# A change to a kernel

A Trainium2 kernel in raw Bass. Each change is traced through the code before it is run; then its result is given, and at the end why.

## The inputs

From the reference program:

~~~python
kernel_name = 'mk_flamingo_gated_d1_seqx_r4_5069a5'
~~~

The reference program's inputs, by name, type and shape:

~~~text
x: float32 [8, 512, 256]
ctx_1024: float32 [8, 512, 256]
g_xattn: float32 [1]
g_ffn: float32 [1]
L0_xattn_Wq: float32 [256, 256]
L0_xattn_Wkv: float32 [32, 256]
L0_xattn_Wc: float32 [256, 256]
L0_ffn_gate_w: float32 [256, 8]
L0_ffn_w1: float32 [8, 256, 1024]
L0_ffn_b1: float32 [8, 1024]
L0_ffn_w2: float32 [8, 1024, 256]
L0_ffn_b2: float32 [8, 256]
~~~

## The kernel

This version passes the check below. Parts that the changes do not touch are left out, as marked.

~~~python
from contextlib import ExitStack
import concourse.bass as bass
from concourse import mybir
P = 128
B, L, D = 8, 512, 256
H = 16
DH = D // H
E, F = 8, 1024
LT, KT, FC = L // P, D // P, F // P
V1 = DH + 1
VW = 32
QUAD = 4
# ... lines 13 to 18 left out
SLOT_TILES = 2
SLOTS = SLOT_TILES * P
TILE = 2 * P
N_TILES = (2 * B * L + E * (TILE - 1)) // TILE
QUEUE = B * L + TILE
DUMMY = E * QUEUE
ROW = D + 4
NO_TOKEN = 65536.0
W_EACH = 2 * (KT * F + FC * D)
TWO_ONES = 1.0019569396972656
F32, BF16, I32, U32 = (mybir.dt.float32, mybir.dt.bfloat16, mybir.dt.int32, mybir.dt.uint32)
# ... lines 30 to 32 left out
AX = mybir.AxisListType
class Chain:
    def __init__(self, engine, sem):
        self.engine, self.sem, self.n = engine, sem, 0
    def step(self, instruction):
        instruction.then_inc(self.sem, 1)
        self.n += 1
    def settle(self):
        self.engine.wait_ge(self.sem, self.n)
    def then(self, instruction):
        self.step(instruction)
        self.settle()
    def restart(self):
        self.settle()
        self.engine.sem_clear(self.sem)
        self.n = 0
# ... lines 49 to 56 left out
        self.sp = f
# ... lines 58 to 67 left out
class AttendSemaphores:
    def __init__(self, sem, nt):
        def of(name):
            return sem(f"{name}_{nt}")
# ... lines 72 to 81 left out
        self.prob_lo_dve = of("prob_lo_dve")
        self.prob_lo_pool = of("prob_lo_pool")
        self.pv_done = of("pv_done")
        self.heads_ready = of("heads_ready")
        self.heads_turned = of("heads_turned")
        self.heads_t_ready = of("heads_t_ready")
        self.y_ready = of("y_ready")
        self.x1_ready = of("x1_ready")
        self.x1_stored = of("x1_stored")
        self.moments_ready = of("moments_ready")
        self.std2_ready = of("std2_ready")
        self.rows_ready = of("rows_ready")
        self.rows_turned = of("rows_turned")
        self.rows_t_ready = of("rows_t_ready")
        self.gate_ready = of("gate_ready")
        self.gap_ready = of("gap_ready")
        self.ratio_ready = of("ratio_ready")
        self.either_ready = of("either_ready")
# ... lines 100 to 109 stand in the diff
    k.w1, k.b1_t, k.w2, k.b2, k.out = w1, b1_t, w2, b2, out
    k.q_split = nc.dram_tensor("q_split", (B, 2, D, L), BF16, kind="Internal").ap()
    k.keys = nc.dram_tensor("keys", (B, STACK, L), BF16, kind="Internal").ap()
    k.values = nc.dram_tensor("values", (B, P, LT * 2 * V1), BF16, kind="Internal").ap()
    k.queue = nc.dram_tensor("queue", (DUMMY + TILE, ROW), F32, kind="Internal").ap()
    k.out_rows = out.rearrange("b l d -> (b l) d")
    k.x_tiles = x.rearrange("b (t p) d -> b p t d", p=P)
    with ExitStack() as whole:
        def sem(name):
            return whole.enter_context(nc.semaphore(name))
        def sb(stack, name, shape, dtype=F32):
            return stack.enter_context(nc.sbuf_tensor(name, shape, dtype))
        def ps(stack, name, shape, dtype=F32):
            return stack.enter_context(nc.psum_tensor(name, shape, dtype))
        k.w_split = sb(whole, "w_split", [P, E, W_EACH], BF16)
# ... lines 125 to 127 left out
        k.n_chosen = sb(whole, "n_chosen", [P, B])
        k.wide = sb(whole, "wide", [1, 1], I32)
        k.ident = sb(whole, "ident", [P, P])
# ... lines 131 to 143 stand in the diff
        general_attend(nc, k, sem, sb, ps, general[1])
        experts(nc, k, sem, sb, ps, general)
def flow(nc, k, sem, sb, ps):
    with ExitStack() as own:
        wq_sb = sb(own, "wq_sb", [P, KT, D])
# ... lines 149 to 153 left out
        x_in = sb(own, "x_in", [P, LT, D])
        turned = sb(own, "turned", [P, KT, L])
        ctx_sb = sb(own, "ctx_sb", [P, KT, L])
# ... lines 157 to 163 stand in the diff
        key_cols = sb(own, "key_cols", [P, LT, STACK], BF16)
# ... lines 165 to 171 left out
        k_st = sb(own, "k_st", [STACK, 3, SLOTS], BF16)
# ... lines 173 to 180 left out
        heads = sb(own, "heads", [P, LT, D])
# ... lines 182 to 193 left out
        slot_f, slot = sb(own, "slot_f", [P, LT, 2]), sb(own, "slot", [P, LT, 2], I32)
# ... lines 195 to 207 left out
        ps_k = ps_e[0][0:STACK, 0:SLOTS]
# ... lines 209 to 216 stand in the diff
        moments_ready, std_ready, rstd_ready = sem("moments_ready"), sem("std_ready"), sem("rstd_ready")
# ... lines 218 to 236 left out
        STEPS = QUAD * QUAD * SLOT_TILES
# ... lines 238 to 250 left out
        DVE_SPLIT_MAX, DVE_COPY_MAX, DVE_CHOOSE, DVE_SHARES, DVE_QUEUE = 25, 27, 24, 27, 28
# ... lines 252 to 258 stand in the diff
            before_it = sum(len(W_AT.get(q, W_TWO if 0 <= q < B else ())) for q in range(-2, p))
            return [before_it + i for i, a in enumerate(at) if a + late == step]
        N_PIECES = 4 * E
        def w_piece(i):
# ... lines 263 to 269 left out
            return hi, lo, stage.rearrange("p (t d) -> p t d", d=D)
# ... lines 271 to 279 left out
        def lagging(p, step, lag, every):
            at = p * STEPS + step - lag
# ... lines 282 to 286 left out
        def _(sp):
            sp.dma_start(x_in[:], k.x_tiles[0]).then_inc(x_loaded, 16)
# ... lines 289 to 291 left out
            sp.dma_start(k.tanh_g[:], k.g[0:1, :].to_broadcast([P, 2])).then_inc(consts_loaded, 16)
# ... lines 293 to 305 left out
            def load_x(b):
                sp.wait_ge(xn_turned, b)
                sp.dma_start(x_in[:], k.x_tiles[b]).then_inc(x_loaded, 16)
# ... lines 309 to 336 left out
                sp.dma_start(q_st[m % 3][ROW_MAX:STACK], max_t[:]).then_inc(max_stored, 16)
# ... lines 338 to 343 stand in the diff
                    load_x(p + 3)
# ... lines 345 to 354 left out
                for i in pieces(p, step, 3):
# ... lines 356 to 361 stand in the diff
            chain = Chain(pool, pool_steps)
# ... lines 363 to 366 left out
            g.memset(key_add[:], 0.0)
# ... lines 368 to 373 stand in the diff
            for square in (k.ident, k.ident_bf):
                g.affine_select(out=square[:], in_=square[:], compare_op=ALU.not_equal, fill=1.0, base=0,
                                pattern=[[-1, P]], channel_multiplier=1)
            g.affine_select(out=k.before[:], in_=k.ones_bf[:], compare_op=ALU.is_gt, fill=0.0, base=0,
                            pattern=[[1, P]], channel_multiplier=-1)
            g.affine_select(out=key_mul[:], in_=key_mul[:], compare_op=ALU.not_equal, fill=FAR, base=-ROW_PAD,
                            pattern=[[0, 1]], channel_multiplier=1)
            g.affine_select(out=key_add[:], in_=key_add[:], compare_op=ALU.not_equal, fill=-FAR, base=-ROW_PAD,
                            pattern=[[0, 1]], channel_multiplier=1).then_inc(pool_ready, 1)
# ... lines 383 to 385 left out
            def query_lo(s):
                pool.wait_ge(q_hi, s + 1)
                g.tensor_tensor(q_hl[:, :, 1, :], q_t[:], q_hl[:, :, 0, :], ALU.subtract).then_inc(q_lo, 1)
            def scatter(e):
                pool.wait_ge(slots_ready, e + 1)
                chain.then(g.tensor_tensor(slot_taken[:], slot_f[:], k.ones_f[:, 0:LT, None].to_broadcast([P, LT, 2]),
                                           ALU.mult))
                chain.then(g.tensor_copy(slot[:], slot_taken[:]))
                for t in range(LT):
                    for c in range(2):
                        pool.indirect_dma_start(k.queue[:], bass.IndirectOffsetOnAxis(ap=slot[:, t, c:c + 1], axis=0),
                                                rows[:, t, :], None).then_inc(scattered, 16)
            for p, step in each_step():
# ... lines 399 to 403 left out
                for i in pieces(p, step, 1):
                    pool.wait_ge(w_hi, i + 1)
# ... lines 406 to 411 stand in the diff
            act.wait_ge(consts_loaded, 16 * 5)
# ... lines 413 to 516 left out
        @block.vector
        def _(dve):
# ... lines 519 to 524 stand in the diff
            v.memset(k.w_split[0:ROW_MAX, 5, :].bitcast(F32), TWO_ONES).then_inc(cleared, 1)
            chain.then(v.memset(key_cols[:, :, ROW_PAD:STACK], 0.0))
# ... lines 527 to 531 left out
            def keys_values(s):
# ... lines 533 to 539 left out
                chain.step(v.tensor_tensor(key_cols[:, :, 2 * DH:3 * DH], kv[:, :, 0:DH], key_cols[:, :, 0:DH],
                                           ALU.subtract))
            def best_key(s, t, bank):
# ... lines 543 to 547 left out
                v.tensor_scalar(chosen[:, t, :], column[:], best[:, t:t + 1], None, ALU.is_equal).then_inc(chosen_ready, 1)
# ... lines 549 to 557 left out
            def places(s):
# ... lines 559 to 567 left out
                v.tensor_tensor(value_cols[:, :, V1:2 * V1], value_f[:], value_cols[:, :, 0:V1],
                                ALU.subtract).then_inc(place_ready, 1)
# ... lines 570 to 573 left out
            def take_max(m, tile, bank):
                t, pair = tile // (H // 2), tile % (H // 2)
                dve.wait_ge(logits_b_ready, MAX_TILES * m + tile + 1)
                v.tensor_reduce(row_max[:, t, 2 * pair:2 * pair + 2], bank.rearrange("p (h r) -> p h r", h=2),
                                AX.X, ALU.max).then_inc(max_taken, 1)
            def split_max(m):
# ... lines 580 to 583 left out
                v.scalar_tensor_tensor(out=max_split[:, :, 1, :], in0=row_max[:], scalar=-1.0, in1=max_split[:, :, 0, :],
                                       op0=ALU.mult, op1=ALU.subtract).then_inc(max_ready, 1)
# ... lines 586 to 590 left out
            def take_heads(b, group):
# ... lines 592 to 595 left out
                v.tensor_tensor(heads[:, :, group * QUAD * DH:(group + 1) * QUAD * DH].rearrange("p t (h c) -> p h t c", h=QUAD),
                                ps_heads[:, :, :, 0:DH], inverse[:].to_broadcast([P, QUAD, LT, DH]),
                                ALU.mult).then_inc(heads_ready, 1)
# ... lines 599 to 622 left out
            def inverse_deviation(p):
# ... lines 624 to 626 left out
                v.scalar_tensor_tensor(out=shift[:, lo:hi, :], in0=moments[:, lo:hi, :, 0], scalar=-1.0,
                                       in1=rstd[:, lo:hi, :], op0=ALU.mult, op1=ALU.mult).then_inc(rstd_ready, 1)
            def choose(e):
# ... lines 630 to 639 left out
                v.tensor_tensor(gap[:], top[:, :, 1], top[:, :, 0], ALU.subtract).then_inc(gap_ready, 1)
# ... lines 641 to 645 left out
                v.tensor_tensor(either[:], is_choice[:, :, 0, :], is_choice[:, :, 1, :], ALU.add).then_inc(either_ready, 1)
# ... lines 647 to 655 left out
            def queue_slots(e):
# ... lines 657 to 665 left out
                v.tensor_reduce(slot_f[:], is_choice[:], AX.X, ALU.add).then_inc(slots_ready, 1)
                dve.wait_ge(slots_ready, e + 1)
            n_d = 0
            for p, step in each_step():
# ... lines 670 to 697 left out
                    queue_slots(e)
# ... lines 699 to 705 stand in the diff
            bank_d, bank_a, bank_e = ([Bank(), Bank()] for _ in range(3))
# ... lines 707 to 718 left out
            def turn_x(s):
                pe.wait_ge(xn_ready, s + 1)
                wait_banks_e()
                turn(x_in, xn_turned)
# ... lines 723 to 900 left out
def general_select(nc, k, sem, sb, ps, block):
    with ExitStack() as own:
# ... lines 903 to 913 left out
        chosen = sb(own, "all_chosen", [P, LT, L], BF16)
        place = sb(own, "all_place", [P, LT, L], BF16)
# ... lines 916 to 937 left out
        ps_v = ps_m[:, 144:144 + LT * 2 * V1].rearrange("p (t c) -> p t c", t=LT)
# ... lines 939 to 945 stand in the diff
        q_ready, q_copied, q_hi, q_lo = sem("all_q_ready"), sem("all_q_copied"), sem("all_q_hi"), sem("all_q_lo")
# ... lines 947 to 951 left out
        def over_batches(engine, ahead, body):
# ... lines 953 to 955 left out
            with engine.Fori(1, B // 2 - 1) as j:
# ... lines 957 to 961 left out
        def _(sp):
# ... lines 963 to 969 left out
            def store_packed(i):
                sp.dma_start(k.keys[bass.ds(i, 1)].rearrange("a c r -> (a c) r"), key_out[:]).then_inc(kv_stored, 16)
                sp.dma_start(k.values[bass.ds(i, 1)].rearrange("a p c -> (a p) c"), value_out[:]).then_inc(kv_stored, 16)
            def batch(i, s, after, two_after):
# ... lines 974 to 985 left out
                if two_after:
                    sp.wait_ge(xn_ready, i + 1)
                    sp.dma_start(x_sb[s][:], k.x_tiles[bass.ds(two_on, 1)].rearrange("a p t d -> p (a t) d")
# ... lines 989 to 1001 left out
        def _(pool):
            chain = Chain(pool, pool_steps)
            g = nc.gpsimd
            g.memset(eps[:], EPS)
# ... lines 1006 to 1011 stand in the diff
                            pattern=[[0, 1]], channel_multiplier=1).then_inc(pool_ready, 1)
# ... lines 1013 to 1056 left out
        def _(dve):
# ... lines 1058 to 1082 left out
            def query_lo(i, s):
                dve.wait_ge(q_hi, KT * (i + 1))
                v.tensor_tensor(q_hl[:, :, 1, :], q_t[s][:], q_hl[:, :, 0, :], ALU.subtract).then_inc(q_lo, 1)
            def one_hot(i, t):
                dve.wait_ge(scores_read, LT * i + t + 1)
                chain.then(v.tensor_copy(best[:, t:t + 1], top8_at[:, t, 0:1]))
                v.tensor_scalar(chosen[:, t, :], column[:], best[:, t:t + 1], None, ALU.is_equal).then_inc(chosen_ready, 1)
            def body(i, s, more):
# ... lines 1091 to 1123 left out
                v.tensor_tensor(value_cols[:, :, V1:2 * V1], value_f[:], value_cols[:, :, 0:V1],
                                ALU.subtract).then_inc(place_ready, 1)
# ... lines 1126 to 1128 left out
                chain.step(v.tensor_copy(k.n_chosen[:, bass.ds(i, 1)], offset[:, LT:LT + 1]))
# ... lines 1130 to 1138 left out
            with dve.Fori(1, B // 2 - 1) as j:
                i_loads[0] = j + 1
                body(2 * j, 0, True)
                i_loads[0] = j + 2
# ... lines 1143 to 1149 stand in the diff
            pe.wait_ge(pool_ready, 1)
            pe.wait_ge(consts_loaded, 16 * 2)
# ... lines 1152 to 1221 left out
def general_attend(nc, k, sem, sb, ps, block):
    with ExitStack() as own:
# ... lines 1224 to 1273 left out
        MAX_FIRST, MAX_HEADS, DVE_SPLIT_MAX, PE_TURN_MAX, DVE_COPY_MAX = 2, 11, 12, 13, 13
# ... lines 1275 to 1282 left out
        def max_tiles(h, nt, half):
            units, _, tiles = sizes(nt)
            each = -(-tiles // (MAX_HEADS * units))
# ... lines 1286 to 1289 left out
        def split_probs(engine, ops, m, b, h, half, units, heads_of, done):
# ... lines 1291 to 1294 left out
            engine.wait_ge(m.prob_hi_ready, u + 1)
            if not (isinstance(b, int) and b == 0 and n < 4):
                engine.wait_ge(m.pv_done, u - 3)
            ops.tensor_tensor(prob_lo[n % 4][:], prob[n % 2][:], prob_hi[n % 4][:], ALU.subtract).then_inc(done, 1)
# ... lines 1299 to 1302 left out
        def sync_program(sp, nt, m, q_loaded, v_loaded):
            def load_queries(b, s):
# ... lines 1305 to 1308 left out
                sp.dma_start(k_st[s][:], k.keys[bass.ds(b, 1)].rearrange("a c r -> (a c) r")).then_inc(q_loaded[s], 16)
# ... lines 1310 to 1322 left out
            def store(e):
                sp.wait_ge(m.x1_ready, e + 1)
                sp.dma_start(k.out[bass.ds(e, 1)].rearrange("a (t p) d -> p (a t) d", p=P), x1).then_inc(m.x1_stored, 16)
            def reload(e):
                sp.wait_ge(m.scattered, 16 * 2 * LT * e)
                sp.dma_start(x1, k.x_tiles[bass.ds(e, 1)].rearrange("a p t d -> p (a t) d")).then_inc(m.x_again, 16)
# ... lines 1329 to 1352 left out
            after_all()
# ... lines 1354 to 1360 stand in the diff
                       allow_small_or_imprecise_dtypes=True).then_inc(m.constants2, 1)
            def scatter(e, some):
                if 0 in some:
                    pool.wait_ge(m.slots_ready, e + 1)
                    chain.then(g.tensor_tensor(slot_taken[:], slot_f[:], k.ones_f[:, 0:LT, None].to_broadcast([P, LT, 2]),
                                               ALU.mult))
                    chain.then(g.tensor_copy(slot[:], slot_taken[:]))
                for t, c in ((n // 2, n % 2) for n in some):
                    pool.indirect_dma_start(k.queue[:], bass.IndirectOffsetOnAxis(ap=slot[:, t, c:c + 1], axis=0),
                                            rows[:, t, :], None).then_inc(m.scattered, 16)
            def body(b, s, more, after):
                chain.restart()
# ... lines 1373 to 1376 left out
                        scatter(b - 1, POOL_SCATTER[h])
# ... lines 1378 to 1383 stand in the diff
            a = nc.scalar
# ... lines 1385 to 1423 left out
            over_batches(act, before_all, body, after_all)
# ... lines 1425 to 1431 stand in the diff
                dve.wait_ge(m.logits_b_ready, tiles * b + tile + 1)
                v.tensor_reduce(row_max[:, t, group * per_tile:(group + 1) * per_tile],
                                ps_b[tile % 2][:].rearrange("p (h r) -> p h r", h=per_tile),
                                AX.X, ALU.max).then_inc(m.max_taken, 1)
            def split_max(b):
# ... lines 1437 to 1439 left out
                chain.then(v.tensor_scalar(max_split[:, :, 0, :], row_max[:], -1.0, None, ALU.mult))
                v.scalar_tensor_tensor(out=max_split[:, :, 1, :], in0=row_max[:], scalar=-1.0, in1=max_split[:, :, 0, :],
                                       op0=ALU.mult, op1=ALU.subtract).then_inc(m.max_ready, 1)
# ... lines 1443 to 1447 left out
            def take_heads(b, group):
# ... lines 1449 to 1453 left out
                v.tensor_tensor(heads[:, :, group * 4 * DH:(group + 1) * 4 * DH].rearrange("p t (h c) -> p h t c", h=4),
                                sums[:, :, :, 0:DH], inverse[:].to_broadcast([P, 4, LT, DH]),
                                ALU.mult).then_inc(m.heads_ready, 1)
# ... lines 1457 to 1465 left out
            def stages(e, h):
# ... lines 1467 to 1489 left out
                if h == DVE_CHOOSE:
# ... lines 1491 to 1498 left out
                    v.tensor_tensor(gap[:], top[:, :, 1], top[:, :, 0], ALU.subtract).then_inc(m.gap_ready, 1)
# ... lines 1500 to 1504 left out
                    v.tensor_tensor(either[:], is_choice[:, :, 0, :], is_choice[:, :, 1, :], ALU.add).then_inc(m.either_ready, 1)
# ... lines 1506 to 1513 left out
                if h == DVE_PLACE:
# ... lines 1515 to 1523 left out
                    v.tensor_reduce(slot_f[:], is_choice[:], AX.X, ALU.add).then_inc(m.slots_ready, 1)
                    dve.wait_ge(m.slots_ready, e + 1)
            def body(b, s, more, after):
# ... lines 1527 to 1542 left out
                chain.then(v.tensor_scalar(token[:], token[:], float(L), None, ALU.add))
                chain.restart()
            def after_all():
# ... lines 1546 to 1552 stand in the diff
            t_ = nc.tensor
            first_of = lambda b: isinstance(b, int) and b == 0
# ... lines 1555 to 1578 left out
            def weighted(b, s, n, own_loads):
# ... lines 1580 to 1586 left out
                for t in range(LT):
                    at = (i * LT + t) * V1
# ... lines 1589 to 1675 left out
        block.vector(lambda dve: vector_program(dve, nt, m, q_loaded, v_loaded))
# ... lines 1677 to 1695 stand in the diff
        tails = sb(own, "tails", [P, N_TILES, 2, 4])
        weight = sb(own, "weight", [P, N_TILES, 2])
        part_a, part_b = sb(own, "part_a", [P, 2]), sb(own, "part_b", [P, 2])
        bias = [sb(own, f"bias{s}", [P, FC]) for s in range(2)]
        x_hi = [sb(own, f"x_hi{s}", [P, KT, TILE], BF16) for s in range(2)]
        x_lo = [sb(own, f"x_lo{s}", [P, KT, TILE], BF16) for s in range(2)]
        hidden = [sb(own, f"hidden{s}", [P, FC, TILE]) for s in range(2)]
        h_hi = [h[:].bitcast(BF16).rearrange("p f (t two) -> p f t two", two=2)[:, :, :, 1] for h in hidden]
        h_lo = [sb(own, f"h_lo{s}", [P, FC, TILE], BF16) for s in range(2)]
        y = [sb(own, f"y{s}", [P, 2, D]) for s in range(2)]
        token_f, token_at = sb(own, "token_f", [P, 2]), sb(own, "token_at", [P, 2], I32)
# ... lines 1707 to 1722 stand in the diff
                engine.drain().then_inc(select_met, 1)
                engine.wait_ge(select_met, 5)
# ... lines 1725 to 1730 stand in the diff
            body(1, 0, 1, True, True)
            with engine.Fori(1, (N_TILES - 3) // 2) as j:
                body(2 * j, j, 0, True, True)
                body(2 * j + 1, j, 1, True, True)
            for i in range(2 * ((N_TILES - 3) // 2), N_TILES):
                body(i, i // 2, i % 2, i + 1 < N_TILES, i + 2 < N_TILES)
# ... lines 1737 to 1756 stand in the diff
                    sp.wait_ge(x_turned, i + 1)
# ... lines 1758 to 1763 left out
        def _(pool):
# ... lines 1765 to 1774 stand in the diff
                pool.wait_ge(y_weighted, i + 1)
                chain.then(g.tensor_tensor(token_f[:], tails[:, bass.ds(i, 1), :, 3].rearrange("p a s -> p (a s)"),
                                           k.ones_f[:, 0:2], ALU.mult))
                chain.then(g.tensor_copy(token_at[:], token_f[:]))
                for t in range(2):
                    pool.indirect_dma_start(k.out_rows, bass.IndirectOffsetOnAxis(ap=token_at[:, t:t + 1], axis=0),
                                            y[s][:, t, :], None, bounds_check=B * L - 1, oob_is_err=False,
                                            compute_op=ALU.add).then_inc(added, 16)
                chain.restart()
            over_tiles(pool, body)
            pool.wait_ge(added, 32 * N_TILES)
        @block.scalar
        def _(act):
            in_general(act, general[0].act, general[1].act)
            a = nc.scalar
            def split_x(i, s):
                act.wait_ge(x_turned, i + 1)
                a.copy(x_hi[s][:], ps_x[:]).then_inc(x_hi_ready, 1)
            def body(i, half, s, more, two_more):
# ... lines 1794 to 1797 left out
                for n in range(PAIRS):
                    act.wait_ge(h_ready, PAIRS * i + n + 1)
                    for c in range(2):
                        f = 2 * n + c
                        last = a.activation(hidden[s][:, f, :], ps_h[n][:, c, :], ACT.Gelu, bias=bias[s][:, f:f + 1])
                    last.then_inc(gelu_done, 1)
            split_x(0, 0)
# ... lines 1805 to 1844 stand in the diff
                tail = tails[:, bass.ds(i, 1)].rearrange("p a s c -> p (a s) c")
# ... lines 1846 to 1852 stand in the diff
                                                  op0=ALU.not_equal, op1=ALU.mult))
                chain.step(v.tensor_tensor(weight[:, bass.ds(i, 1), :].rearrange("p a s -> p (a s)"), part_a[:], part_b[:], ALU.add))
                dve.wait_ge(x_hi_ready, i + 1)
                v.tensor_tensor(x_lo[s][:], ps_x[:], x_hi[s][:], ALU.subtract).then_inc(x_lo_ready, 1)
            def finish(i, s):
                dve.wait_ge(y_summed, i + 1)
                if not first(i, 2):
                    dve.wait_ge(added, 32 * (i - 1))
                e = load_expert(dve, i)
                b2_own = b2_all[:, bass.ds(e, 1), :].to_broadcast([P, 2, D])
                v.tensor_tensor(y[s][:], ps_y[s][:], b2_own, ALU.add).then_inc(y_biased, 1)
                dve.wait_ge(y_biased, i + 1)
                for t in range(2):
                    last = v.tensor_scalar(y[s][:, t, :], y[s][:, t, :],
                                           weight[:, bass.ds(i, 1), t:t + 1].rearrange("p a s -> p (a s)"), None, ALU.mult)
                last.then_inc(y_weighted, 1)
            def body(i, half, s, more, two_more):
                chain.restart()
# ... lines 1871 to 1883 left out
        def _(pe):
            in_general(pe, general[0].pe, general[1].pe)
            t_ = nc.tensor
            def turn(i, half, s):
# ... lines 1888 to 1893 left out
                last.then_inc(x_turned, 1)
# ... lines 1895 to 1908 left out
            def layer2(i, s):
# ... lines 1910 to 1914 left out
                for t in range(2):
                    token = slice(t * P, (t + 1) * P)
                    for q, (f, hs, part) in enumerate(terms):
                        last = t_.matmul(ps_y[s][:, t, :], hs[s][:, f, token],
                                         k.w2_split[:, bass.ds(e, 1), part, f, :].rearrange("p a d -> p (a d)"),
                                         start=(q == 0), stop=(q == len(terms) - 1))
                last.then_inc(y_summed, 1)
            def body(i, half, s, more, two_more):
                if more:
                    turn(i + 1, half + s, 1 - s)
# ... lines 1925 to 1931 stand in the diff
def kernel(x, ctx_1024, g_xattn, g_ffn, L0_xattn_Wq, L0_xattn_Wkv, L0_xattn_Wc, L0_ffn_gate_w,
# ... lines 1933 to 1959 left out
~~~

## The check

Each version is built for the chip and then run in the instruction-level simulator with its race detector on. The run must end, and the outputs must be finite and agree with the reference within bounds. A version can fail by a data race, a semaphore race, a deadlock, NaN or inf, wrong values, a read of memory that it has not written, or a refusal by the build. The simulator fills memory that was never written with NaN and refuses most reads of bytes that still belong to an earlier tile. The race detector takes semaphore waits and drains, with what follows from them, as order. Queue order serves between TensorE's matmuls and transposes, except in the row-tile case below; on another engine it does not order a compute instruction's write after an earlier compute instruction's read, whatever the distance. It also counts as data races, when nothing orders them, two engines on one PSUM bank and 32-partition quadrant, reads included; two matmuls from different row tiles of one tiling mode into one bank and quadrant; and two Pool instructions in which different Q7 cores both read or both write the same 16 partitions, the cores being counted from each operand's start partition. A wait on an engine's compute instruction covers its earlier compute instructions. Most reads of SBUF or PSUM bytes last written under another tensor's name are refused, padding included.

## Change 1, to the kernel above

~~~diff
--- before.py
+++ after.py
@@ -100,10 +100,43 @@
         self.ranked = of("ranked")
         self.slots_ready = of("slots_ready")
         self.scattered = of("scattered")
-        self.attend_steps = of("attend_steps")
-        self.attend_pool_steps = of("attend_pool_steps")
         self.x_again = of("x_again")
         self.constants2 = of("constants2")
+def pad_places(v, chain, k, placed):
+    chain.then(v.tensor_tensor(k.pad_f[:], k.queue_at[:], k.n_queued[:], ALU.add))
+    v.tensor_copy(k.pad_at[:], k.pad_f[:]).then_inc(placed, 1)
+def tile_tables(v, chain, k, scratch):
+    table = N_TILES * E
+    mine, past = (scratch[:, c * table:(c + 1) * table].rearrange("p (i e) -> p i e", e=E) for c in range(2))
+    full = scratch[:, 2 * table:2 * table + E * (QUEUE // TILE)].rearrange("p (e n) -> p e n", e=E)
+    first_row = scratch[:, 2 * table + E * (QUEUE // TILE):][:, 0:N_TILES]
+    every = lambda a: a[:, None, :].to_broadcast([P, N_TILES, E])
+    each = lambda a: a[:, :, None].to_broadcast([P, N_TILES, E])
+    chain.then(v.tensor_tensor(full, k.n_queued[:, :, None].to_broadcast([P, E, QUEUE // TILE]),
+                               k.tile_row[:, None, 0:QUEUE // TILE].to_broadcast([P, E, QUEUE // TILE]), ALU.is_gt))
+    chain.then(v.tensor_reduce(k.needed[:], full, AX.X, ALU.add))
+    chain.then(v.tensor_tensor_scan(k.tiles_end[:], k.ones_f[:, 0:E], k.needed[:], 0.0, ALU.mult, ALU.add))
+    chain.then(v.tensor_tensor(k.tiles_start[:], k.tiles_end[:], k.needed[:], ALU.subtract))
+    chain.step(v.tensor_tensor(mine, each(k.tile_no), every(k.tiles_start), ALU.is_ge))
+    chain.then(v.tensor_tensor(past, each(k.tile_no), every(k.tiles_end), ALU.is_ge))
+    chain.step(v.scalar_tensor_tensor(out=k.queue_shift[:], in0=k.tiles_start[:], scalar=-float(TILE), in1=k.queue_at[:],
+                                      op0=ALU.mult, op1=ALU.add))
+    chain.then(v.tensor_tensor(mine, mine, past, ALU.subtract))
+    chain.step(v.tensor_reduce(k.valid[:], mine, AX.X, ALU.add))
+    chain.then(v.tensor_tensor(past, mine, every(k.expert_no), ALU.mult))
+    chain.then(v.tensor_reduce(k.tile_expert[:], past, AX.X, ALU.add))
+    chain.step(v.tensor_copy(k.expert_of[:], k.tile_expert[:]))
+    chain.then(v.tensor_tensor(past, mine, every(k.queue_shift), ALU.mult))
+    chain.step(v.tensor_reduce(first_row, past, AX.X, ALU.add))
+    chain.then(v.tensor_scalar(k.left[:], k.tile_row[:], -float(DUMMY), None, ALU.add))
+    chain.then(v.tensor_tensor(k.valid[:], k.valid[:], k.left[:], ALU.mult))
+    chain.then(v.scalar_tensor_tensor(out=k.valid[:], in0=k.valid[:], scalar=float(DUMMY), in1=first_row, op0=ALU.add,
+                                      op1=ALU.add))
+    chain.then(v.tensor_copy(k.row_of[:], k.valid[:]))
+def pad_queues(sp, k, padded, before):
+    for at in [sp.value_load(k.pad_at[0:1, n:n + 1], min_val=0, max_val=DUMMY) for n in range(E)]:
+        sp.dma_start(k.queue[bass.ds(at, TILE)].rearrange("(s p) c -> p s c", p=P), k.padding[:, None, :].to_broadcast([P, 2, ROW])).then_inc(padded, 16)
+    sp.wait_ge(padded, 16 * (before + E))
 def program(nc, x, ctx_t, g, wq_t, wkv_t, wc_t, gate_w, w1, b1_t, w2, b2, out):
     k = Shared()
     k.ctx_t, k.g, k.wq_t, k.wkv_t, k.wc_t, k.gate_w = ctx_t, g, wq_t, wkv_t, wc_t, gate_w
@@ -131,13 +164,23 @@
         k.ident_bf = sb(whole, "ident_bf", [P, P], BF16)
         k.before = sb(whole, "before", [P, P], BF16)
         k.ones_bf = sb(whole, "ones_bf", [P, P], BF16)
-        k.ones_f = sb(whole, "ones_f", [P, LT + 1])
+        k.ones_f = sb(whole, "ones_f", [P, E])
         k.tanh_g = sb(whole, "tanh_g", [P, 2])
         k.wc_sb = sb(whole, "wc_sb", [P, KT, D])
         k.gate_sb = sb(whole, "gate_sb", [P, KT, E])
         k.expert_no = sb(whole, "expert_no", [P, E])
         k.queue_at = sb(whole, "queue_at", [P, E])
         k.n_queued = sb(whole, "n_queued", [P, E])
+        k.tile_no, k.tile_row = sb(whole, "tile_no", [P, N_TILES]), sb(whole, "tile_row", [P, N_TILES])
+        k.padding = sb(whole, "padding", [P, ROW])
+        k.needed, k.tiles_end, k.tiles_start = (sb(whole, n, [P, E]) for n in ("needed", "tiles_end", "tiles_start"))
+        k.queue_shift = sb(whole, "queue_shift", [P, E])
+        k.valid, k.left = sb(whole, "valid", [P, N_TILES]), sb(whole, "left", [P, N_TILES])
+        k.tile_expert = sb(whole, "tile_expert", [P, N_TILES])
+        k.row_of, k.expert_of = sb(whole, "row_of", [P, N_TILES], I32), sb(whole, "expert_of", [P, N_TILES], I32)
+        k.pad_f, k.pad_at = sb(whole, "pad_f", [P, E]), sb(whole, "pad_at", [P, E], I32)
+        k.padded = sem("padded")
+        k.dve_steps, k.pool_steps = sem("dve_steps"), sem("pool_steps")
         flow(nc, k, sem, sb, ps)
         general = Programs(), Programs()
         general_select(nc, k, sem, sb, ps, general[0])
@@ -157,7 +200,7 @@
         q_t = sb(own, "q_t", [P, KT, L])
         q_hl = sb(own, "q_hl", [P, KT, 2, L], BF16)
         chosen = sb(own, "chosen", [P, LT, L], BF16)
-        place = sb(own, "place", [P, LT, SLOTS], BF16)
+        place = chosen[:, :, 0:SLOTS]
         top8, top8_at = sb(own, "top8", [P, LT, 8]), sb(own, "top8_at", [P, LT, 8], U32)
         best = sb(own, "best", [P, LT])
         kv = sb(own, "kv", [P, LT, 2 * DH])
@@ -209,8 +252,9 @@
         ps_v = ps_e[1][:, 0:SLOT_TILES * V1].rearrange("p (t c) -> p t c", t=SLOT_TILES)
         consts_loaded, pool_ready, cleared, tanh_ready = (sem("consts_loaded"), sem("pool_ready"), sem("cleared"),
                                                           sem("tanh_ready"))
+        pads_placed, padding_ready = sem("flow_pads_placed"), sem("padding_ready")
         dve_ready = sem("dve_ready")
-        steps, pool_steps = sem("flow_steps"), sem("flow_pool_steps")
+        steps, pool_steps = k.dve_steps, k.pool_steps
         w_loaded = [sem(f"w_loaded{c}") for c in range(2)]
         w_hi, w_lo = sem("w_hi"), sem("w_lo")
         x_loaded, ctx_loaded = sem("x_loaded"), sem("ctx_loaded")
@@ -252,7 +296,7 @@
         POOL_QUERY_LO, POOL_SCATTER = 8, 29
         SP_X, SP_QUERIES, SP_CTX, SP_STORE, SP_X_AGAIN, SP_MAX = 2, 10, 16, 16, 19, 28
         W_ORDER = (0, 1, 2, 3, 4, 7, 5, 6)
-        W_AT = {-2: (4, 10, 18, 26), -1: (4, 10, 18, 26), 6: (4, 10, 18, 26), 7: (4, 10, 18, 26), 8: (0, 1, 4, 6)}
+        W_AT = {-2: (4, 10, 18, 26), -1: (4, 10, 18, 26), 6: (4, 10, 18, 26), 7: (4, 10, 18, 26), 8: (0, 1, 13, 24)}
         W_TWO = (10, 20)
         def pieces(p, step, late=0):
             at = W_AT.get(p, W_TWO if 0 <= p < B else ())
@@ -338,6 +382,8 @@
             load_piece(0)
             load_piece(1)
             load_x_again(0)
+            sp.wait_ge(padding_ready, 1)
+            sp.dma_start(k.queue[DUMMY:DUMMY + TILE].rearrange("(s p) c -> p s c", p=P), k.padding[:, None, :].to_broadcast([P, 2, ROW])).then_inc(k.padded, 16)
             for p, step in each_step():
                 m, s, e = p + 1, p + 2, p - 1
                 if step == SP_X and p > -3 and is_batch(p + 3):
@@ -356,6 +402,8 @@
                     if i + 2 < N_PIECES:
                         load_piece(i + 2)
             sp.wait_ge(x1_stored, 16 * B)
+            sp.wait_ge(pads_placed, 1)
+            pad_queues(sp, k, k.padded, 1)
         @block.gpsimd
         def _(pool):
             g = nc.gpsimd
@@ -368,6 +416,9 @@
             g.memset(k.ones_bf[:], 1.0)
             g.iota(column[:], pattern=[[1, L]], base=0, channel_multiplier=0, allow_small_or_imprecise_dtypes=True)
             g.iota(k.expert_no[:], pattern=[[1, E]], base=0, channel_multiplier=0, allow_small_or_imprecise_dtypes=True)
+            g.iota(k.tile_no[:], pattern=[[1, N_TILES]], base=0, channel_multiplier=0, allow_small_or_imprecise_dtypes=True)
+            g.iota(k.tile_row[:], pattern=[[TILE, N_TILES]], base=0, channel_multiplier=0,
+                   allow_small_or_imprecise_dtypes=True)
             g.iota(token[:], pattern=[[P, LT]], base=0, channel_multiplier=1, allow_small_or_imprecise_dtypes=True)
             chain.then(g.iota(k.queue_at[:], pattern=[[QUEUE, E]], base=0, channel_multiplier=0,
                               allow_small_or_imprecise_dtypes=True))
@@ -406,6 +457,7 @@
                     hi, lo, stage = w_piece(i)
                     g.tensor_tensor(lo, stage, hi, ALU.subtract).then_inc(w_lo, 1)
             pool.wait_ge(scattered, 16 * 2 * LT * B)
+            chain.restart()
         @block.scalar
         def _(act):
             a = nc.scalar
@@ -519,6 +571,8 @@
             v = nc.vector
             chain = Chain(dve, steps)
             v.memset(k.n_queued[:], 0.0)
+            chain.then(v.memset(k.padding[:], 0.0))
+            v.memset(k.padding[:, D + 3:ROW], NO_TOKEN).then_inc(padding_ready, 1)
             v.memset(offset[:], 0.0)
             v.memset(k.ones_f[:], 1.0)
             v.memset(v_st[:], 0.0)
@@ -699,7 +753,9 @@
                 for tile in (max_tiles(step) if is_batch(m) else ()):
                     take_max(m, tile, ps_d[n_d % 2][:])
                     n_d += 1
-            chain.settle()
+            pad_places(v, chain, k, pads_placed)
+            tile_tables(v, chain, k, x_in[:].rearrange("p t d -> p (t d)"))
+            chain.restart()
         @block.tensor
         def _(pe):
             t_ = nc.tensor
@@ -939,7 +995,7 @@
         x_loaded = [sem(f"all_x_loaded{s}") for s in range(2)]
         ctx_loaded = [sem(f"all_ctx_loaded{s}") for s in range(2)]
         consts_loaded = sem("all_consts_loaded")
-        steps, pool_steps = sem("all_select_steps"), sem("all_select_pool_steps")
+        steps, pool_steps = k.dve_steps, k.pool_steps
         pool_ready = sem("all_pool_ready")
         stats_ready, std_ready, xn_ready = sem("all_stats_ready"), sem("all_std_ready"), sem("all_xn_ready")
         xn_turned, xn_t_ready = sem("all_xn_turned"), sem("all_xn_t_ready")
@@ -1006,6 +1062,7 @@
             g.memset(key_mul[:], 1.0)
             g.memset(key_add[:], 0.0)
             chain.then(g.iota(column[:], pattern=[[1, L]], base=0, channel_multiplier=0, allow_small_or_imprecise_dtypes=True))
+            chain.restart()
             g.affine_select(out=key_mul[:], in_=key_mul[:], compare_op=ALU.not_equal, fill=FAR, base=-ROW_PAD,
                             pattern=[[0, 1]], channel_multiplier=1)
             g.affine_select(out=key_add[:], in_=key_add[:], compare_op=ALU.not_equal, fill=-FAR, base=-ROW_PAD,
@@ -1143,7 +1200,7 @@
                 body(2 * j + 1, 1, True)
             body(B - 2, 0, True)
             body(B - 1, 1, False)
-            chain.settle()
+            chain.restart()
         @block.tensor
         def _(pe):
             t_ = nc.tensor
@@ -1354,7 +1411,7 @@
         def pool_program(pool, nt, m, q_loaded, v_loaded):
             units, _, _ = sizes(nt)
             g = nc.gpsimd
-            chain = Chain(pool, m.attend_pool_steps)
+            chain = Chain(pool, k.pool_steps)
             def before_all():
                 g.memset(eps[:], EPS)
                 g.iota(token[:], pattern=[[P, LT]], base=-L, channel_multiplier=1,
@@ -1378,6 +1435,7 @@
             def after_all():
                 scatter(B - 1, range(2 * LT))
                 pool.wait_ge(m.scattered, 16 * 2 * LT * B)
+                chain.restart()
             over_batches(pool, before_all, body, after_all)
         def scalar_program(act, nt, m, q_loaded, v_loaded):
             units, _, _ = sizes(nt)
@@ -1425,7 +1483,7 @@
         def vector_program(dve, nt, m, q_loaded, v_loaded):
             units, per_tile, tiles = sizes(nt)
             v = nc.vector
-            chain = Chain(dve, m.attend_steps)
+            chain = Chain(dve, k.dve_steps)
             first_of = lambda b: isinstance(b, int) and b == 0
             def take_max(b, tile):
                 t, group = tile // (H // per_tile), tile % (H // per_tile)
@@ -1546,7 +1604,7 @@
                 take_heads(B - 1, 3)
                 for h in range(H):
                     stages(B - 1, h)
-                chain.settle()
+                chain.restart()
             over_batches(dve, before_all, body, after_all)
         def tensor_program(pe, nt, m, q_loaded, v_loaded):
             units, per_tile, tiles = sizes(nt)
@@ -1677,19 +1735,6 @@
         block.tensor(lambda pe: tensor_program(pe, nt, m, q_loaded, v_loaded))
 def experts(nc, k, sem, sb, ps, general):
     with ExitStack() as own:
-        full = sb(own, "full", [P, E, QUEUE // TILE])
-        thresholds = sb(own, "thresholds", [P, QUEUE // TILE])
-        tile_no = sb(own, "tile_no", [P, N_TILES])
-        needed, end, start = (sb(own, n, [P, E]) for n in ("needed", "tiles_end", "tiles_start"))
-        ones_e = sb(own, "ones_e", [P, E])
-        mine, past = sb(own, "mine", [P, N_TILES, E]), sb(own, "past", [P, N_TILES, E])
-        valid, first_row = sb(own, "valid", [P, N_TILES]), sb(own, "first_row", [P, N_TILES])
-        tile_expert = sb(own, "tile_expert", [P, N_TILES])
-        row_of = sb(own, "row_of", [P, N_TILES], I32)
-        expert_of = sb(own, "expert_of", [P, N_TILES], I32)
-        pad_f = sb(own, "pad_f", [P, E + 1])
-        pad_at = sb(own, "pad_at", [P, E + 1], I32)
-        padding = sb(own, "padding", [P, 2, ROW])
         b1_sb = sb(own, "b1_sb", [P, E, FC])
         b2_all = sb(own, "b2_all", [P, E, D])
         xg = [sb(own, f"xg{s}", [P, 2, ROW]) for s in range(2)]
@@ -1707,16 +1752,16 @@
         ps_x = ps(own, "ps_x", [P, KT, TILE])
         ps_h = [ps(own, f"ps_h{n}", [P, 2, TILE]) for n in range(FC // 2)]
         ps_y = [ps(own, f"ps_y{s}", [P, 2, D]) for s in range(2)]
-        bias_loaded, tables_ready, scheduled = sem("bias_loaded"), sem("tables_ready"), sem("scheduled")
-        padded, x_turned = sem("padded"), sem("x_turned")
+        bias_loaded, x_turned = sem("bias_loaded"), sem("x_turned")
         row_loaded = [sem(f"row_loaded{s}") for s in range(2)]
         tail_taken, x_hi_ready, x_lo_ready = sem("tail_taken"), sem("x_hi_ready"), sem("x_lo_ready")
         h_ready, gelu_done, h_lo_ready = sem("h_ready"), sem("gelu_done"), sem("h_lo_ready")
         y_summed, y_biased, y_weighted, added = sem("y_summed"), sem("y_biased"), sem("y_weighted"), sem("added")
-        dve_steps, pool_steps = sem("experts_steps"), sem("experts_pool_steps")
+        dve_steps, pool_steps = k.dve_steps, k.pool_steps
         PAIRS = FC // 2
-        select_met, attend_met = sem("select_met"), sem("attend_met")
-        def in_general(engine, select_all, attend_all):
+        select_met, attend_met, pads_placed, tables_met = (sem("select_met"), sem("attend_met"), sem("pads_placed"),
+                                                           sem("tables_met"))
+        def in_general(engine, select_all, attend_all, finish=None):
             flag = engine.value_load(k.wide[0:1, 0:1], min_val=0, max_val=1)
             with engine.If(flag > 0):
                 select_all(engine)
@@ -1725,6 +1770,10 @@
                 attend_all(engine)
                 engine.drain().then_inc(attend_met, 1)
                 engine.wait_ge(attend_met, 5)
+                if finish:
+                    finish()
+                engine.drain().then_inc(tables_met, 1)
+                engine.wait_ge(tables_met, 5)
         block = own.enter_context(nc.Block())
         def over_tiles(engine, body):
             body(0, 0, 0, True, True)
@@ -1737,20 +1786,18 @@
         def first(i, n=1):
             return isinstance(i, int) and i < n
         def load_expert(engine, i):
-            return engine.value_load(expert_of[0:1, bass.ds(i, 1)], min_val=0, max_val=E - 1)
+            return engine.value_load(k.expert_of[0:1, bass.ds(i, 1)], min_val=0, max_val=E - 1)
         @block.sync
         def _(sp):
-            in_general(sp, general[0].sp, general[1].sp)
+            def pad():
+                sp.wait_ge(pads_placed, 1)
+                pad_queues(sp, k, k.padded, E + 1)
+            in_general(sp, general[0].sp, general[1].sp, pad)
             sp.dma_start(b1_sb[:], k.b1_t).then_inc(bias_loaded, 16)
             sp.dma_start(b2_all[:].rearrange("p e d -> p (e d)"),
                          k.b2.rearrange("e d -> (e d)")[None, :].to_broadcast([P, E * D])).then_inc(bias_loaded, 16)
-            sp.wait_ge(scheduled, 1)
-            pads = [sp.value_load(pad_at[0:1, n:n + 1], min_val=0, max_val=DUMMY) for n in range(E + 1)]
-            for at in pads:
-                sp.dma_start(k.queue[bass.ds(at, TILE)].rearrange("(s p) c -> p s c", p=P), padding[:]).then_inc(padded, 16)
-            sp.wait_ge(padded, 16 * (E + 1))
             def load(i, s):
-                row = sp.value_load(row_of[0:1, bass.ds(i, 1)], min_val=0, max_val=DUMMY)
+                row = sp.value_load(k.row_of[0:1, bass.ds(i, 1)], min_val=0, max_val=DUMMY)
                 sp.dma_start(xg[s][:], k.queue[bass.ds(row, TILE)].rearrange("(s p) c -> p s c", p=P)).then_inc(row_loaded[s], 16)
             def body(i, half, s, more, two_more):
                 if two_more:
@@ -1765,10 +1812,6 @@
             in_general(pool, general[0].pool, general[1].pool)
             g = nc.gpsimd
             chain = Chain(pool, pool_steps)
-            exact = dict(allow_small_or_imprecise_dtypes=True)
-            g.iota(thresholds[:], pattern=[[TILE, QUEUE // TILE]], base=0, channel_multiplier=0, **exact)
-            g.iota(tile_no[:], pattern=[[1, N_TILES]], base=0, channel_multiplier=0, **exact)
-            g.memset(ones_e[:], 1.0).then_inc(tables_ready, 1)
             def body(i, half, s, more, two_more):
                 if not first(i):
                     pool.wait_ge(added, 32 * i)
@@ -1805,40 +1848,13 @@
             over_tiles(act, body)
         @block.vector
         def _(dve):
-            in_general(dve, general[0].dve, general[1].dve)
             v = nc.vector
             chain = Chain(dve, dve_steps)
-            every = lambda a: a[:, None, :].to_broadcast([P, N_TILES, E])
-            each = lambda a: a[:, :, None].to_broadcast([P, N_TILES, E])
-            chain.step(v.memset(padding[:], 0.0))
-            dve.wait_ge(tables_ready, 1)
-            chain.then(v.tensor_tensor(full[:], k.n_queued[:, :, None].to_broadcast([P, E, QUEUE // TILE]),
-                                       thresholds[:, None, :].to_broadcast([P, E, QUEUE // TILE]), ALU.is_gt))
-            chain.step(v.memset(padding[:, :, D + 3:ROW], NO_TOKEN))
-            chain.step(v.tensor_tensor(pad_f[:, 0:E], k.queue_at[:], k.n_queued[:], ALU.add))
-            chain.step(v.memset(pad_f[:, E:E + 1], float(DUMMY)))
-            chain.then(v.tensor_reduce(needed[:], full[:], AX.X, ALU.add))
-            chain.step(v.tensor_copy(pad_at[:], pad_f[:]))
-            chain.then(v.tensor_tensor_scan(end[:], ones_e[:], needed[:], 0.0, ALU.mult, ALU.add))
-            chain.then(v.tensor_tensor(start[:], end[:], needed[:], ALU.subtract))
-            chain.step(v.tensor_tensor(mine[:], each(tile_no), every(start), ALU.is_ge))
-            chain.then(v.tensor_tensor(past[:], each(tile_no), every(end), ALU.is_ge))
-            chain.then(v.tensor_tensor(mine[:], mine[:], past[:], ALU.subtract))
-            chain.step(v.tensor_reduce(valid[:], mine[:], AX.X, ALU.add))
-            chain.then(v.tensor_tensor(past[:], mine[:], every(k.expert_no), ALU.mult))
-            chain.then(v.tensor_reduce(tile_expert[:], past[:], AX.X, ALU.add))
-            chain.then(v.scalar_tensor_tensor(out=start[:], in0=start[:], scalar=-float(TILE), in1=k.queue_at[:],
-                                              op0=ALU.mult, op1=ALU.add))
-            chain.then(v.tensor_tensor(mine[:], mine[:], every(start), ALU.mult))
-            chain.step(v.tensor_reduce(first_row[:], mine[:], AX.X, ALU.add))
-            chain.then(v.tensor_scalar(tile_no[:], tile_no[:], float(TILE), -float(DUMMY), ALU.mult, ALU.add))
-            chain.then(v.tensor_tensor(tile_no[:], tile_no[:], valid[:], ALU.mult))
-            chain.then(v.scalar_tensor_tensor(out=first_row[:], in0=first_row[:], scalar=float(DUMMY), in1=tile_no[:],
-                                              op0=ALU.add, op1=ALU.add))
-            chain.then(v.tensor_copy(row_of[:], first_row[:]))
-            v.tensor_copy(expert_of[:], tile_expert[:]).then_inc(scheduled, 1)
+            def tables():
+                pad_places(v, chain, k, pads_placed)
+                tile_tables(v, chain, k, hidden[0][:].rearrange("p f t -> p (f t)"))
+            in_general(dve, general[0].dve, general[1].dve, tables)
             dve.wait_ge(bias_loaded, 32)
-            dve.wait_ge(scheduled, 1)
             def prepare(i, half, s):
                 e = load_expert(dve, i)
                 dve.wait_ge(row_loaded[s], 16 * (half + 1))
@@ -1846,7 +1862,7 @@
                 v.tensor_copy(tail, xg[s][:, :, D:ROW]).then_inc(tail_taken, 1)
                 v.tensor_copy(bias[s][:], b1_sb[:, bass.ds(e, 1), :].rearrange("p a f -> p (a f)"))
                 dve.wait_ge(tail_taken, i + 1)
-                this = tile_expert[:, bass.ds(i, 1)]
+                this = k.tile_expert[:, bass.ds(i, 1)]
                 chain.step(v.scalar_tensor_tensor(out=part_a[:], in0=tail[:, :, 2], scalar=this, in1=tail[:, :, 0],
                                                   op0=ALU.is_equal, op1=ALU.mult))
                 chain.then(v.scalar_tensor_tensor(out=part_b[:], in0=tail[:, :, 2], scalar=this, in1=tail[:, :, 1],
@@ -1925,7 +1941,6 @@
                 layer1(i, s)
                 if not first(i):
                     layer2(i - 1, 1 - s)
-            pe.wait_ge(scheduled, 1)
             turn(0, 0, 0)
             over_tiles(pe, body)
             layer2(N_TILES - 1, (N_TILES - 1) % 2)
~~~

### Trace

1. The diff, in order.
 - `AttendSemaphores`: drops `attend_steps` and `attend_pool_steps`. Adds `pad_places`, `tile_tables`, `pad_queues`.
 - `program`: `ones_f` widens from 5 to 8 columns; new whole-kernel buffers `tile_no`, `tile_row`, `padding`, `needed` to `pad_at`; semaphores `padded`, `dve_steps`, `pool_steps`.
 - `flow`: `place` becomes `chosen[:, :, 0:SLOTS]`; chains move to the shared semaphores; `W_AT[8]` becomes `(0, 1, 13, 24)`; SP pads the dummy rows and queues; Pool makes two iotas and restarts; DVE fills `padding` and ends with the tables in `x_in`.
 - Select and attend: shared step semaphores, each program ending in `chain.restart()`; the select Pool also restarts after its iota.
 - `experts`: local table buffers and `scheduled` go; `in_general` takes `finish`; DVE passes `tables`, SP passes `pad`.

2. Sizes. `N_TILES` = (8192 + 8·255)//256 = 39. `table` = 312, so `mine` and `past` take columns 0 to 623, `full` takes 8·17 = 136 to 759, and `first_row` takes 39 to 798. `x_in` has 4·256 = 1024 columns and `hidden[0]` has 8·256 = 2048. Both hold the scratch.

3. Table arithmetic. Does a DVE step read a result not yet landed? `full`, `needed`, `tiles_end`, `tiles_start` each use `chain.then`. `mine` is a step, and the `then` on `past` settles both before `mine - past`. `queue_shift` is settled by that same subtraction's wait. `valid` is settled by the next product, `expert_of` by the product after it, and `first_row` by the `then` on `left`. An invalid tile gives 0 + DUMMY + 0; a valid one gives 256·i − DUMMY + DUMMY + queue_at − 256·start. Both are the intended rows.

4. New names. `tile_no` and `tile_row` are written by Pool before the settled `queue_at` iota, and `pool_ready` is raised later on that queue. The DVE wait on it is in lines left out. `padding` is zeroed with `chain.then`, then column `D + 3` is written with an increment of `padding_ready`, which SP waits on. `pad_at` is written by the copy that raises `pads_placed`, and SP waits on that before `value_load`.

5. DMA padding in flow. Dummy rows count 16 and eight pads count 128: `pad_queues(sp, k, k.padded, 1)` waits for 16·9. Pads start at `queue_at + n_queued`, beyond the scattered slots, so the bytes do not meet. In the general branch the base is 9 and eight more make 16·17. The counts agree.

6. `W_AT[8]`. Pieces: 4 + 4 for −2 and −1, 12 for 0 to 5, 4 + 4 + 4 for 6 to 8, total 32 = `4 * E`. The last piece with lateness 3 falls on step 27. Queue work for expert batch 7 occurs in pass 8 at step 28, so that pass reaches beyond 27.

7. `place` over `chosen`. Do PE reads of one precede DVE writes of the other? The deciding waits in `best_key` and `places` are left out. No finding can rest there. The same holds for any whole use of the widened `ones_f`; the printed uses slice `0:LT` or `0:2`.

8. Shared semaphores across programs. Flow's DVE chain ends with `restart()`, which settles, clears and sets `n` to 0. Experts then builds `chain = Chain(dve, dve_steps)` with `n = 0` before `in_general`. If the flag is set, select and attend use their own `Chain` objects on the same semaphore and each ends in `restart()`, so the value is 0 when `tables()` begins. That side is consistent.

9. What does `tables()` leave behind? `n` is a Python count, advanced while the code is traced, branch taken or not. `pad_places` adds 1 (its copy raises `placed`). `tile_tables` adds 18: full, needed, end, start, mine, past, shift, mine, valid, past, expert, expert_of, past, first_row, left, valid, valid, row_of. So `n = 19` after `in_general`, and `tables` has no restart. `finish()` is indented under `with engine.If(flag > 0):`.

10. Flag set at run time: the 19 increments happen, so semaphore = 19 = `n`. Flag clear: DVE skips them, and the semaphore is 0 from flow's clear. The only statement between is `dve.wait_ge(bias_loaded, 32)`, which SP satisfies. The first `prepare` then does `chain.step` (n = 20, value 1) and `chain.then` (n = 21, value 2). It emits `wait_ge(dve_steps, 21)`. Only DVE raises this semaphore, and DVE is the one waiting. Even a body reached first would hang at `chain.restart()`, whose settle asks for 19.

11. Could something unseen rescue it? A restart in lines 1871 to 1883 would itself settle at 19. The previous version built its table chain outside the branch, so its count matched on both paths. The remaining question is the flag. `flow` is the main path sized for `SLOTS = 256` chosen keys, and `wide` selects the fallback. The computation of `wide` is not printed, but ordinary inputs should leave it 0, since otherwise much of flow's work would be redone.

12. Other removals. `scheduled` also ordered PE and SP behind the tables; these are now made in flow before the experts block, as `k.wide` is, and in the branch `tables_met` reaches 5 after a drain on every engine.

13. Weighing. Arithmetic, sizes and pad counts close. The `place` alias is undecided from the printed lines. The certain fault on the unbranched path is DVE waiting for 21 with a semaphore that stops at 2; the weight sums never finish, and the output DMAs wait behind them. The forecast is a hang at the first expert tile, unless the inputs set `wide`.

Verdict before the run: it deadlocks (chance of passing: 10 in 100).

### Result

The version deadlocked.

~~~text
DeadlockException: Deadlock detected!
simulate(): machine quiescent with 29 timeline(s) still parked — deadlock:
  core 0 I-10001: parked on SemWait { wait: SyncWait { sync_type: semaphore, id: 234, ant_name: Some("x_turned"), wait_mode: sem_ge_imm, wait_value: Some(2), wait_reg: None }, receive_overhead_ns: 8 }
  core 0 I-12254: parked on SemWait { wait: SyncWait { sync_type: semaphore, id: 101, ant_name: Some("dve_steps"), wait_mode: sem_ge_imm, wait_value: Some(21), wait_reg: None }, receive_overhead_ns: 7 }
[cut]
~~~

## Trying a fix

Steps 9 and 10 found it: `I-12254` waits for `dve_steps` to reach 21, which is the 19 traced in `tables` plus two from the first `prepare`. `I-10001` waits for `x_turned` to reach 2. The message is cut there. The branch must leave count and semaphore at 0.

~~~diff
--- before.py
+++ after.py
@@ -1854,4 +1854,5 @@
                 pad_places(v, chain, k, pads_placed)
                 tile_tables(v, chain, k, hidden[0][:].rearrange("p f t -> p (f t)"))
+                chain.restart()
             in_general(dve, general[0].dve, general[1].dve, tables)
             dve.wait_ge(bias_loaded, 32)
~~~

The restart settles at 19, clears `dve_steps` and returns `n` to 0 inside the branch; the skipped path already holds 0 from the restart that ends `flow`. The first `prepare` then waits for 2 on both paths. No tile is added. The remaining risk is what the hang hid: the `chosen` and `place` alias, and the values of the expert phase. Flow itself evidently ended, which favours a pass. Chance of passing: 88 in 100.

The patched version passed the check.

The run confirms that the hang is gone and that the values agree, the `chosen` alias included; the patched version was not run on a chip. The patch cures the fault. It adds one settle and clear inside the branch, and gives up no part of the change. With `wide` clear, as the hang at 21 implies, the run skipped the restart itself, so the taken path rests on reading the code.

## Why change 1 failed

The deciding rule comes from the code: a count kept at build time must match the increments made at run time on either path. Before the change the table chain stood after `in_general`, outside the `If`, so both paths ran its increments. A chip would hang too, since the Trainium skill's page on debugging hangs lists unsatisfiable semaphore waits as a cause; this was not run.

The trace in hindsight. Steps 9 and 10 decided it, and they hold. The 21 in the message also shows that `prepare` came before any body's restart.

Step 7's aside that the printed uses of `ones_f` slice `0:LT` or `0:2` needs correction: `tile_tables` prints `k.ones_f[:, 0:E]`, and flow prints `v.memset(k.ones_f[:], 1.0)`, both over the whole widened buffer. It had no part in the verdict. Step 1 has every select and attend program end in `chain.restart()`; for the select Pool the diff adds a restart only after its iota, not at its end, which did not bear on the verdict either.

Step 11 guessed that `wide` is 0, its computation being left out; the hang settles that, since a taken branch would have brought the semaphore to 19 and met the wait. Step 7 stayed open on left-out waits in `best_key` and `places`. Step 12's order of the tables before PE and SP rests on unprinted lines of flow. The patched version keeps both and passed.

To carry over. When chained instructions move inside a run-time `If`, compare the count kept at build time with the semaphore on the path that skips them, and see that the branch leaves both where it found them.
